# A change to a kernel

A Trainium2 kernel in raw Bass. Each change is traced through the code before it is run; then its result is given, and at the end why.

## The inputs

The reference program's inputs, by name, type and shape:

~~~text
x: int32 [8, 512]
L0_tok_emb: float32 [8000, 256]
L0_attn_global_memory: float32 [1, 16, 64, 16]
L0_attn_conv_w: float32 [256, 256, 4]
L0_attn_conv_b: float32 [256]
L0_attn_mix_w: float32 [512, 256]
L0_attn_mix_b: float32 [256]
L0_attn_out_w: float32 [256, 256]
L0_attn_out_b: float32 [256]
L0_ffn_ln_g: float32 [256]
L0_ffn_ln_b: float32 [256]
L0_ffn_w_qkv: float32 [3072, 256]
L0_ffn_w_lo: float32 [256, 1024]
L0_ffn_rt_q: float32 [2, 256]
L0_ffn_rt_kv: float32 [2, 256]
L0_ffn_qnorm_g: float32 [2, 256]
L0_ffn_cnorm_g: float32 [2, 256]
L0_ffn_null_kv: float32 [2, 2, 16, 1, 64]
L0_ffn_w_q: float32 [2, 1024, 256]
L0_ffn_w_kv: float32 [2, 2048, 256]
L0_ffn_w_out: float32 [2, 256, 1024]
L1_attn_Wq: float32 [256, 512]
L1_attn_bq: float32 [512]
L1_attn_Wk: float32 [256, 512]
L1_attn_bk: float32 [512]
L1_attn_Wv: float32 [256, 512]
L1_attn_bv: float32 [512]
L1_attn_Wg: float32 [256, 512]
L1_attn_bg: float32 [512]
L1_attn_Wo: float32 [512, 256]
L1_attn_bo: float32 [256]
L1_ffn_rw1: float32 [256, 1024]
L1_ffn_rb1: float32 [1024]
L1_ffn_rw2: float32 [1024, 8]
L1_ffn_rb2: float32 [8]
L1_ffn_ew1: float32 [8, 256, 1024]
L1_ffn_eb1: float32 [8, 1024]
L1_ffn_ew2: float32 [8, 1024, 256]
L1_ffn_eb2: float32 [8, 256]
~~~

## The kernel

This version passes the check below. Parts that the changes do not touch are left out, as marked.

~~~python
from contextlib import ExitStack
import concourse.bass as bass
from concourse import mybir
F32 = mybir.dt.float32
I32 = mybir.dt.int32
BF16 = mybir.dt.bfloat16
ALU = mybir.AluOpType
ACT = mybir.ActivationFunctionType
AX = mybir.AxisListType
P = 128
B, T, C = 8, 512, 256
NT = T // P
VOCAB = 8000
LN_EPS = 1e-5
# ... lines 15 to 17 left out
HCOL = 32
# ... lines 19 to 23 left out
class Scope:
# ... lines 25 to 32 left out
    def sb(self, name, shape, dt=F32):
        return self.ctx.enter_context(self.nc.sbuf_tensor(name, shape, dt))
    def ps(self, name, shape, dt=F32):
        return self.ctx.enter_context(self.nc.psum_tensor(name, shape, dt))
    def sem(self, name):
        s = self.ctx.enter_context(self.nc.semaphore(name))
        self.sems.append(s)
        return s
# ... lines 41 to 53 left out
        self.eng, self.sem, self.n = eng, sem, 0
    def step(self, ins):
        self.n += 1
        ins.then_inc(self.sem, 1)
        self.eng.wait_ge(self.sem, self.n)
# ... lines 59 to 68 left out
def rows(dram, b):
    return dram[bass.ds(b, 1)].rearrange("a (t p) c -> p (a t) c", p=P)
def embed(nc, d):
    with Scope(nc) as s:
# ... lines 73 to 77 left out
        added, stored = s.sem("pe_added"), s.sem("h0_stored")
# ... lines 79 to 101 left out
def layer0_attention(nc, d):
    with Scope(nc) as s:
        ident = s.sb("ident1", [P, P])
# ... lines 105 to 115 left out
        eps = s.sb("eps1", [P, 1])
        def two(name, shape, dt=F32):
            return [s.sb(f"{name}_{k}", shape, dt) for k in range(STREAMS)]
        H = two("h1t", [P, NT, C])
        ST = two("st1", [P, NT, 6])
        MV = two("mv1", [P, NT, 2])
        SD = two("sd1", [P, NT])
        RSTD = two("rstd1", [P, NT])
# ... lines 124 to 126 left out
        XP = [f[:, 0:NT * NH * HV].rearrange("p (t h s) -> p t h s", h=NH, s=HV) for f in XPF]
        XS = [f[:, 0:(NT - 1) * NH * HV].rearrange("p (t c) -> p t c", t=NT - 1) for f in XSF]
        GP = [f[:, 0:NH * HV].rearrange("p (h s) -> p h s", s=HV) for f in GPF]
# ... lines 130 to 132 left out
        AT = two("aT", [KS, NH, T], BF16)
        BT = two("bT", [KS, NH, T], BF16)
        XT = two("xT1", [P, 2, T])
        GA = SA
        OV = [a[:, :, :, :].rearrange("p h s d -> p (h s d)")[:, 0:8 * P].bitcast(F32) for a in SA]
        GT = two("gT", [KS, NH, P], BF16)
        MX = two("mx1", [P, NT, NH])
# ... lines 140 to 142 left out
        EX = two("E1", [P, 2, 1024])
        REC = two("rec1", [P, NH])
# ... lines 145 to 150 left out
        CATT = [e[:, 0, 0:4 * P].rearrange("p (c n) -> p c n", n=P) for e in EX]
        Z = [e[:, 0, 512:512 + C] for e in EX]
        GATE = [e[:, 0, 768:768 + C] for e in EX]
        MIXED = [e[:, 1, 0:C] for e in EX]
        MIXT = [e[:, 1, 256:256 + 2 * P].rearrange("p (c n) -> p c n", n=P) for e in EX]
        SC = [e[0:2 * GR, 1, 512:512 + T] for e in EX]
        PSA = [s.ps(f"psA1_{k}", [P, 2, 512]) for k in range(STREAMS)]
        PSO = [s.ps(f"psO1_{k}", [P, 512]) for k in range(STREAMS)]
        PSX = [s.ps(f"psX1_{k}", [P, 512]) for k in range(STREAMS)]
# ... lines 160 to 209 left out
        CONV, TURN, GTURN, LIMIT, SHIFT, DIFF, UNIT = 1, 4, 12, 14, 22, 23, 25
        GATES = UNIT + NH2 + 2
        SCORE = GATES + 5 * NT
        with nc.Fori(0, B // STREAMS) as pair:
            with nc.Block() as block:
# ... lines 215 to 241 left out
                def _(dve):
                    def program(k):
                        w = sig[k]
                        h, st, mv, sd, rstd, xp, gp, mx, rec = H[k], ST[k], MV[k], SD[k], RSTD[k], XP[k], GP[k], MX[k], REC[k]
                        le, lo, ls, gl, bc, z, gate, m = LE[k], LO[k], LS[k], GL[k], BC[k], Z[k], GATE[k], MIXED[k]
                        psA, psO, psX = PSA[k], PSO[k], PSX[k]
# ... lines 248 to 366 left out
                def _(act):
                    def program(k):
                        w = sig[k]
                        psA, psX, xT, catT, mixT, xp = PSA[k], PSX[k], XT[k], CATT[k], MIXT[k], XP[k]
# ... lines 371 to 431 left out
                def _(pe):
                    def program(k):
                        w = sig[k]
                        xp, xs, gp, xT, aT, bT, gT, E = XP[k], XS[k], GP[k], XT[k], AT[k], BT[k], GT[k], EX[k]
                        psA, psO, psX = PSA[k], PSO[k], PSX[k]
# ... lines 437 to 525 left out
                        def values(i):
                            u, half = i // 2, i % 2
                            kind, n = units[u]
                            pe.wait_ge(w.exp_done, i + 1)
                            if half == 0:
                                pe.wait_ge(w.bc_used, 2)
                                if u:
                                    pe.wait_ge(w.ov_ready, u)
                            if u == 1:
                                pe.wait_ge(w.xs_in, 32)
                            for c in range(8):
                                hd = 8 * half + c
                                if kind == "global":
                                    v = GPF[k][:, HV * hd:HV * hd + HCOL]
                                elif n % 2 == 0:
                                    v = XPF[k][:, HV * (NH * (n // 2) + hd):HV * (NH * (n // 2) + hd) + HCOL]
                                else:
                                    v = XSF[k][:, HV * (NH * (n // 2) + hd):HV * (NH * (n // 2) + hd) + HCOL]
                                last = nc.tensor.matmul(psO[HCOL * (hd % 4):HCOL * (hd % 4) + HCOL, P * (hd // 4):P * (hd // 4) + P],
                                                        v, E[:, i % 2, P * c:P * c + P], start=True, stop=True,
                                                        tile_position=(0, HCOL * (hd % 4)))
                            last.then_inc(w.pv_done, 1)
# ... lines 548 to 609 left out
FH, FD = 16, 64
INNER = FH * FD
HP = FH // 2
GR = 2
NW = NT - 1
NQ, NKV, CTX = 64, 256, T - P
# ... lines 616 to 622 left out
def norm_stats(dve, order, src, st, mv, mv_ready, tiles):
    for j in range(tiles):
        last = dve.bn_stats(st[:, j, :], src[:, j, :])
    order.step(last)
    for j in range(tiles):
        last = dve.bn_aggr(mv[:, j, :], st[:, j, :])
    last.then_inc(mv_ready, 1)
def route(nc, d):
    with Scope(nc) as s:
        ident = s.sb("ident_r", [P, P])
# ... lines 633 to 653 left out
        psT = s.ps("psT_r", [P, 512])
        tables_in, rows_in, cleared = s.sem("tables_in"), s.sem("rows_in"), s.sem("rows_cleared")
        dm_ready, ln_ready, exp_ready = s.sem("dm_ready"), s.sem("ln_ready"), s.sem("exp_ready_r")
        kv_ready, pos_ready, posT_psum, posT_ready, stored = [s.sem(n) for n in (
            "kv_ready", "pos_ready", "posT_psum", "posT_ready", "masks_stored")]
        dve_order = s.sem("dve_order_r")
# ... lines 660 to 737 left out
def local_attention(nc, d):
    QUADS = FH // 4
    items = [(n, f) for n in range(NT) for f in range(QUADS)]
    with Scope(nc) as s:
        ident = s.sb("ident3", [P, P])
# ... lines 743 to 749 left out
        eps = s.sb("eps3", [P, 1])
        x = s.sb("x3", [P, NT, C])
        st = s.sb("st3", [P, NT, 6])
        mv = s.sb("mv3", [P, NT, 2])
        sd = s.sb("sd3", [P, NT])
# ... lines 755 to 766 left out
        E = s.sb("E3", [P, 3, 4, 2 * P])
# ... lines 768 to 771 left out
        psT = s.ps("psT3", [P, 2, 512])
        psO = s.ps("psO3", [P, 2, 512])
# ... lines 774 to 777 left out
        S = {n: s.sem(n + "_3") for n in names}
# ... lines 779 to 796 left out
        TURN, VALUE = 2, 3
# ... lines 798 to 806 left out
        with nc.Fori(0, B) as b:
            with nc.Block() as block:
# ... lines 809 to 882 left out
                def _(act):
# ... lines 884 to 896 left out
                    for t in steps:
                        if t < N:
# ... lines 899 to 902 left out
                            for q in range(4):
                                last = nc.scalar.activation(E[:, t % 3, q, 2 * P - w:], sm[:, t % 2, q, 2 * P - w:], ACT.Exp,
                                                            bias=nm[:, t % 2, q:q + 1], scale=FD ** -0.5, accum_out=rs[:, t % 3, q:q + 1])
# ... lines 906 to 916 left out
                def _(pe):
# ... lines 918 to 950 left out
                    def scores(i):
# ... lines 952 to 957 left out
                        for q in range(4):
                            r = slice(FD * (q % 2), FD * (q % 2) + FD)
                            hp = 2 * f + q // 2
                            c0 = 256 * (q // 2) + 256 - w
# ... lines 962 to 975 left out
                    for t in steps:
# ... lines 977 to 991 left out
                        if 0 <= i < N:
# ... lines 993 to 995 left out
                            for half in range(2):
                                pe.wait_ge(et_ready, 2 * i + half + 1)
                                for c in parts:
                                    for q in (2 * half, 2 * half + 1):
                                        hd = 4 * f + q
                                        r = FD * (q % 2)
                                        last = nc.tensor.matmul(psO[r:r + FD, o, P * half:P * half + P], v[:, n - 1 + c, FD * hd:FD * hd + FD],
                                                                eT[:, i % 2, q, c, :], start=(c == parts[0]), stop=(c == 1),
                                                                tile_position=(0, r))
                            last.then_inc(o_psum, 1)
                        if t >= QUADS_DONE and (t - QUADS_DONE) % QUADS == 0:
# ... lines 1007 to 1009 left out
                            for c in range(HP):
                                last = nc.tensor.matmul(psO[:, o, 0:C], atT[:, n % 2, c, :], wlo[:, c, :], start=(c == 0), stop=(c == HP - 1))
                            last.then_inc(y_psum, 1)
            s.clear(S.values())
def grouped_attention(nc, d):
    KEYS = CTX + 1
    QW = NW * NQ
# ... lines 1017 to 1023 stand in the diff
        qg = s.sb("qg4", [P, GR, 2])
        cg = s.sb("cg4", [P, GR, 2])
        nv = s.sb("nv4", [P, GR, HP, FD])
        x = s.sb("x4", [P, NT, C])
        h = s.sb("h4", [P, NT, C])
        loc = s.sb("loc4", [P, NT, C])
        kvb = s.sb("kvb4", [P, GR, KEYS])
        pos = s.sb("pos4", [P, GR, NW])
        cnt = s.sb("cnt4", [P, GR, NW])
# ... lines 1033 to 1040 stand in the diff
        kT = s.sb("kT4", [P, HP, GR, KEYS])
        v = s.sb("v4", [P, GR, NW, INNER])
        sm = s.sb("sm4", [P, 2, KEYS])
        nm = s.sb("nm4", [P, 4])
        rs = s.sb("rs4", [P, 2, HP])
        rr = s.sb("rr4", [P, HP])
        E = s.sb("E4", [P, 4, KEYS])
# ... lines 1048 to 1054 stand in the diff
        psY = s.ps("psY4", [P, 2, 512])
        w_in, set_up = s.sem("w_in4"), s.sem("set_up4")
        names = ("h_in", "ss_ready", "nrm_ready", "u_ready", "oh_ready", "ut_psum", "uct_ready", "uqt_psum", "uqt_ready",
                 "oht_psum", "oht_ready", "q_psum", "q_ready", "k_psum", "k_ready", "v_psum", "v_ready",
                 "s_psum", "nm_ready", "e_ready", "et_psum", "et_ready", "o_psum", "o_used", "on_ready", "ot_psum", "ot_ready",
                 "og_psum", "og_ready", "y_psum", "h_ready", "stored", "dve_order")
        S = {n: s.sem(n + "_4") for n in names}
        (h_in, ss_ready, nrm_ready, u_ready, oh_ready, ut_psum, uct_ready, uqt_psum, uqt_ready, oht_psum, oht_ready,
         q_psum, q_ready, k_psum, k_ready, v_psum, v_ready, s_psum, nm_ready, e_ready, et_psum, et_ready,
         o_psum, o_used, on_ready, ot_psum, ot_ready, og_psum, og_ready, y_psum, h_ready, stored, dve_order) = S.values()
        with nc.Block() as block:
            @block.sync
            def _(sp):
# ... lines 1068 to 1076 left out
                sp.dma_start(sm[:, 0, 0:HP * GR], d["null_k"]).then_inc(w_in, 16)
# ... lines 1078 to 1084 left out
        TURN, VALUE = 2, 3
        NORM, OTURN, OUT, BACK = 4, 5, 6, 7
# ... lines 1087 to 1091 left out
        with nc.Fori(0, B) as b:
            with nc.Block() as block:
                @block.sync
                def _(sp):
                    sp.dma_start(x[:, :, :], rows(d["x1"], b)).then_inc(h_in, 16)
                    sp.dma_start(pos[:, :, :], d["pos"].rearrange("p (g b w) -> p g b w", g=GR, b=B)[:, :, bass.ds(b, 1), :]
                                 .rearrange("p g b w -> p g (b w)")).then_inc(h_in, 16)
                    for g in range(GR):
                        row = d["kvb"].rearrange("(r b) n -> r b n", b=B)[g * NW + NW - 1, bass.ds(b, 1), :]
                        sp.dma_start(kvb[:, g, 1:KEYS], row.to_broadcast([P, CTX])).then_inc(h_in, 16)
                    sp.dma_start(h[:, :, :], rows(d["h1"], b)).then_inc(h_in, 16)
                    sp.dma_start(loc[:, :, :], rows(d["loc"], b)).then_inc(h_in, 16)
                    sp.wait_ge(h_ready, NT)
                    sp.dma_start(rows(d["h2"], b), h[:, :, :]).then_inc(stored, 16)
                    sp.wait_ge(stored, 16)
                @block.vector
                def _(dve):
# ... lines 1109 to 1113 left out
                    dve.sem_inc(ss_ready, 1)
# ... lines 1115 to 1117 left out
                    for j in range(NT):
                        nc.vector.tensor_scalar(x[:, j, :], x[:, j, :], nrm[:, j:j + 1], C ** 0.5, ALU.mult, ALU.mult).then_inc(u_ready, 1)
                    for g in range(GR):
                        for w in range(NW):
                            nc.vector.tensor_scalar(oh[:, g, w, :], iota[:, :], pos[:, g, w:w + 1], None, ALU.is_equal).then_inc(oh_ready, 1)
# ... lines 1123 to 1145 left out
                    for t in steps:
                        if t < N:
# ... lines 1148 to 1155 left out
                            else:
                                nc.vector.tensor_reduce(nm[:, t % 4:t % 4 + 1], psS[:, t % 2, 0:n], AX.X, ALU.min).then_inc(nm_ready, 1)
# ... lines 1158 to 1170 left out
                        u = ended(t, NORM)
                        if u is not None:
                            order.step(nc.vector.reciprocal(rr[:, :], rs[:, u % 2, :]))
                            dve.wait_ge(o_used, HP * (u + 1))
                            nc.vector.tensor_tensor(on[:, u % 2], on[:, u % 2], rr[:, :, None].to_broadcast([P, HP, FD]),
                                                    ALU.mult).then_inc(on_ready, 1)
                        u = ended(t, OUT)
                        if u is not None:
# ... lines 1179 to 1185 stand in the diff
                            j = w + 1
                            dve.wait_ge(y_psum, w + 1)
                            order.step(nc.vector.tensor_tensor(loc[:, j, :], loc[:, j, :], psY[:, 1, C:2 * C], ALU.add))
                            order.step(nc.vector.tensor_scalar(loc[:, j, :], loc[:, j, :], cnt[:, 0, w:w + 1], None, ALU.mult))
                            nc.vector.tensor_tensor(h[:, j, :], h[:, j, :], loc[:, j, :], ALU.add).then_inc(h_ready, 1)
                    nc.vector.tensor_tensor(h[:, 0, :], h[:, 0, :], loc[:, 0, :], ALU.add).then_inc(h_ready, 1)
                @block.scalar
                def _(act):
# ... lines 1194 to 1201 stand in the diff
                        nc.scalar.copy(kT[:, hp, g, 1:KEYS], psS[:, i % 2, 0:CTX]).then_inc(k_ready, 1)
                    for i in range(GR * NW * 2):
                        act.wait_ge(v_psum, i + 1)
                        g, t, c = i // (2 * NW), i // 2 % NW, i % 2
                        nc.scalar.copy(v[:, g, t, 512 * c:512 * c + 512], psT[:, i % 2, :]).then_inc(v_ready, 1)
                    for t in steps:
                        if t < N:
                            w, g, hp = items[t]
# ... lines 1210 to 1221 left out
                        if 0 <= i < N:
# ... lines 1223 to 1226 left out
                            nc.scalar.copy(eT[:, i % 2, 0:n], psT[:, i % 2, 0:n]).then_inc(et_ready, 1)
                        u = ended(t, OTURN)
                        if u is not None:
# ... lines 1230 to 1232 left out
                            nc.scalar.copy(oT[:, u % 2].rearrange("p c n -> p (c n)"), psY[:, 0, :]).then_inc(ot_ready, 1)
                @block.tensor
                def _(pe):
                    pe.wait_ge(u_ready, NT)
                    for c in range(2):
                        for j in range(NW):
                            last = nc.tensor.transpose(psS[:, c, P * j:P * j + P], x[:, j, P * c:P * c + P], ident[:, :])
                        last.then_inc(ut_psum, 1)
                    pe.wait_ge(oh_ready, GR * NW)
                    for g in range(GR):
# ... lines 1243 to 1254 stand in the diff
                    for i in range(GR * HP):
                        g, hp = i // HP, i % HP
                        if i >= 2:
                            pe.wait_ge(q_ready, i - 1)
                        for c in range(2):
                            last = nc.tensor.matmul(psY[:, i % 2, 0:QW], wq[:, g, c, P * hp:P * hp + P], uqT[:, g, c, :],
                                                    start=(c == 0), stop=(c == 1))
# ... lines 1262 to 1276 left out
                    pe.wait_ge(q_ready, GR * HP)
                    pe.wait_ge(k_ready, GR * HP)
                    pe.wait_ge(v_ready, GR * NW * 2)
                    pe.wait_ge(oht_ready, 1)
                    for t in steps:
# ... lines 1282 to 1313 left out
                            last.then_inc(ot_psum, 1)
                        u = ended(t, OUT)
                        if u is not None:
                            pe.wait_ge(ot_ready, u + 1)
                            if u >= 1:
                                pe.wait_ge(og_ready, u)
                            if u >= GR and u % GR == 0:
# ... lines 1321 to 1328 stand in the diff
                            pe.wait_ge(og_ready, u + 1)
                            for g in range(GR):
                                last = nc.tensor.matmul(psY[:, 1, C:2 * C], ohT[:, g, u // GR, :], og[:, g, :], start=(g == 0), stop=(g == GR - 1))
                            last.then_inc(y_psum, 1)
            s.clear(S.values())
D1 = 512
DC = D1 // P
HID = 1024
HC = HID // P
NE, CAP = 8, 1024
NTILE = B * NT
ROWS_E = CAP // P
def layer1_attention(nc, d):
    HG = 4
    with Scope(nc) as s:
        ident = s.sb("ident5", [P, P])
# ... lines 1345 to 1355 left out
        eps = s.sb("eps5", [P, 1])
        def two(name, shape):
            return [s.sb(f"{name}_{k}", shape) for k in range(STREAMS)]
        H = two("h5", [P, NT, C])
        ST = two("st5", [P, NT, 6])
        MV = two("mv5", [P, NT, 2])
        SD = two("sd5", [P, NT])
        RSTD = two("rstd5", [P, NT])
        X = two("x5", [P, NT, C])
        XT = two("xT5", [P, 2, T])
        QKT = two("qkT5", [P, 2, DC, T])
        HT = [q[:, :, :, :].rearrange("p a c t -> p (a c) t") for q in QKT]
        V = two("v5", [P, NT, D1])
        GATE = two("gate5", [P, NT, D1])
        SM = two("sm5", [P, NT, P])
        MX = two("mx5", [P, NT])
        NM = two("nm5", [P, NT])
        RS = two("rs5", [P, NT])
        EX = two("E5", [P, NT, P])
        ET = two("eT5", [P, NT, P])
        AT = two("aT5", [P, NT - 1, 3 * P])
        OG = two("og5", [P, 2, D1])
        OGT = two("ogT5", [P, 2, DC, P])
        LGT = two("lgT5", [P, T])
        LG = two("lg5", [P, NT, NE])
        PSA = [s.ps(f"psA5_{k}", [P, 2, 512]) for k in range(STREAMS)]
        PSX = [s.ps(f"psX5_{k}", [P, 512]) for k in range(STREAMS)]
        PSO = [s.ps(f"psO5_{k}", [P, 512]) for k in range(STREAMS)]
        w_in = s.sem("w_in5")
# ... lines 1385 to 1388 left out
        class Signals:
            def __init__(self, k):
                (self.h_in, self.mv_ready, self.sd_ready, self.xn_ready, self.xt_psum, self.xt_ready, self.qk_psum,
# ... lines 1392 to 1395 left out
                 self.dve_order) = self.all = [s.sem(f"{n}_5_{k}") for n in names]
# ... lines 1397 to 1418 left out
        TURN, QK, DIAG, VG = 1, 3, 11, 12
# ... lines 1420 to 1422 left out
        NORM = MIX + 3 * NT + 1
        TURN2 = NORM + 1
        HIDDEN = TURN2 + 2
        LOGITS = HIDDEN + HC
        with nc.Fori(0, B // STREAMS) as pair:
            with nc.Block() as block:
                @block.sync
                def _(sp):
                    def program(k):
                        w, b = sig[k], pair * STREAMS + k
                        yield 0
                        sp.dma_start(H[k][:, :, :], rows(d["h2"], b)).then_inc(w.h_in, 16)
# ... lines 1435 to 1444 stand in the diff
                    def program(k):
                        w = sig[k]
                        h, x, rstd, v, gate, sm, mx, E, rs, og = H[k], X[k], RSTD[k], V[k], GATE[k], SM[k], MX[k], EX[k], RS[k], OG[k]
                        psA, psX, psO = PSA[k], PSX[k], PSO[k]
                        order = Chain(dve, w.dve_order)
                        def scaled(n):
                            dve.wait_ge(w.sd_ready, n)
                            order.step(nc.vector.reciprocal(rstd[:, :], SD[k][:, :]))
                            dve.wait_ge(w.mv_ready, n)
                            for j in range(NT):
                                nc.vector.tensor_scalar(x[:, j, :], h[:, j, :], MV[k][:, j, 0:1], rstd[:, j:j + 1],
                                                        ALU.subtract, ALU.mult).then_inc(w.xn_ready, 1)
                        def value_or_gate(i):
# ... lines 1458 to 1461 left out
                            nc.vector.tensor_tensor(dst, psA[:, i % 2, :], bvg[:, D1 * a:D1 * a + D1], ALU.add).then_inc(w.vg_used, 1)
# ... lines 1463 to 1474 left out
                        nc.vector.tensor_scalar(NM[k][:, :], mx[:, :], -D1 ** -0.5, None, ALU.mult).then_inc(w.nm_ready, 1)
# ... lines 1476 to 1480 left out
                        nc.vector.tensor_tensor(E[:, :, :], E[:, :, :], rs[:, :, None].to_broadcast([P, NT, P]), ALU.mult).then_inc(w.en_ready, 1)
                        for i in range(3, 2 * NT):
                            yield from value_or_gate(i)
                        for j in range(NT):
# ... lines 1485 to 1489 left out
                            nc.vector.tensor_tensor(og[:, j % 2, :], psO[:, :], gate[:, j, :], ALU.mult).then_inc(w.og_ready, 1)
# ... lines 1491 to 1507 left out
                def _(act):
                    def program(k):
                        w = sig[k]
                        xT, psA, psX, psO = XT[k], PSA[k], PSX[k], PSO[k]
                        yield 0
                        act.wait_ge(w.mv_ready, 1)
                        nc.scalar.activation(SD[k][:, :], MV[k][:, :, 1], ACT.Sqrt, bias=eps[:, 0:1]).then_inc(w.sd_ready, 1)
                        for c in range(2):
                            yield TURN + c + 0.5
                            act.wait_ge(w.xt_psum, c + 1)
                            nc.scalar.copy(xT[:, c, :], psX[:, :]).then_inc(w.xt_ready, 1)
                        for i in range(2 * DC):
                            yield QK + i + 0.5
                            act.wait_ge(w.qk_psum, i + 1)
                            nc.scalar.activation(QKT[k][:, i // DC, i % DC, :], psA[:, i % 2, :], ACT.Identity, bias=bqk[:, i:i + 1]).then_inc(w.qk_ready, 1)
# ... lines 1523 to 1530 left out
                        nc.scalar.copy(ET[k][:, :, :], psX[:, :].rearrange("p (t q) -> p t q", q=P)).then_inc(w.et_ready, 1)
                        for i in range(NT - 1):
# ... lines 1533 to 1535 left out
                            nc.scalar.copy(AT[k][:, i, 0:n], psA[:, i % 2, 0:n]).then_inc(w.a_ready, 1)
# ... lines 1537 to 1539 left out
                        for j in range(NT):
                            yield MIX + 3 * j + 1.5
                            act.wait_ge(w.ogt_psum, j + 1)
                            nc.scalar.copy(OGT[k][:, j % 2], psX[:, :].rearrange("p (c q) -> p c q", q=P)).then_inc(w.ogt_ready, 1)
# ... lines 1544 to 1559 left out
                def _(pe):
                    def program(k):
                        w = sig[k]
                        x, xT, qkT, aT, v, E, og, ogT = X[k], XT[k], QKT[k], AT[k], V[k], EX[k], OG[k], OGT[k]
                        psA, psX, psO = PSA[k], PSX[k], PSO[k]
# ... lines 1565 to 1618 left out
                        def mix(i):
                            if i:
                                pe.wait_ge(w.og_ready, i)
                            else:
                                pe.wait_ge(w.et_ready, 1)
                            for j in range(i):
                                c0 = P * (i - j - 1)
                                nc.tensor.matmul(psO[:, :], aT[:, j, c0:c0 + P], v[:, j, :], start=(j == 0), stop=False)
                            nc.tensor.matmul(psO[:, :], ET[k][:, i, :], v[:, i, :], start=(i == 0), stop=True).then_inc(w.o_psum, 1)
                        yield MIX
                        mix(0)
                        for j in range(NT):
                            yield MIX + 3 * j + 1
                            pe.wait_ge(w.og_ready, j + 1)
# ... lines 1633 to 1650 left out
                        for i in range(HC):
                            yield HIDDEN + i
                            pe.wait_ge(w.xt_ready, 4)
                            if i >= 2:
                                pe.wait_ge(w.hid_ready, i - 1)
                            for c in range(2):
                                last = nc.tensor.matmul(psA[:, i % 2, :], rw1[:, c, P * i:P * i + P], xT[:, c, :], start=(c == 0), stop=(c == 1))
                            last.then_inc(w.hid_psum, 1)
                        yield LOGITS
                        pe.wait_ge(w.hid_ready, HC)
                        for c in range(HC):
                            r = HCOL * (c % HG)
                            last = nc.tensor.matmul(psO[r:r + HCOL, :], rw2[:, c, :], HT[k][:, c, :], start=(c < HG), stop=(c >= HC - HG),
                                                    tile_position=(0, r))
# ... lines 1665 to 1672 left out
def experts(nc, d):
    with Scope(nc) as so:
        put = so.sb("put", [P, 2, NTILE], I32)
# ... lines 1676 to 1680 left out
def dispatch(nc, d, put, get, prob):
    with Scope(nc) as s:
# ... lines 1683 to 1686 left out
        hx = s.sb("hx6", [P, NTILE, C])
# ... lines 1688 to 1690 left out
        zero = s.sb("zero6", [P, NTILE])
        cum = s.sb("cum6", [P, NTILE, NE])
        posn = s.sb("posn6", [P, NTILE, NE])
        v = s.sb("v6", [P, 2, NTILE])
        fi = s.sb("fi6", [P, 2, NTILE])
        ex = s.sb("ex6", [P, NTILE])
        ps1 = s.sb("ps1_6", [P, NTILE])
        keep = s.sb("keep6", [P, NTILE])
# ... lines 1699 to 1728 stand in the diff
                rk = rank[:, None, :].to_broadcast([P, NTILE, NE])
                for c in range(2):
                    order.step(nc.vector.tensor_reduce(v[:, c, :], lg[:, :, :], AX.X, ALU.max))
                    order.step(nc.vector.tensor_tensor(tmp[:, :, :], lg[:, :, :], bc(v[:, c, :]), ALU.is_equal))
                    order.step(nc.vector.tensor_tensor(tmp[:, :, :], tmp[:, :, :], rk, ALU.mult))
                    order.step(nc.vector.tensor_reduce(fi[:, c, :], tmp[:, :, :], AX.X, ALU.max))
                    order.step(nc.vector.tensor_tensor(mk[:, c], rk, bc(fi[:, c, :]), ALU.is_equal))
                    if c == 0:
                        order.step(nc.vector.scalar_tensor_tensor(out=lg[:, :, :], in0=mk[:, 0], scalar=TAKEN, in1=lg[:, :, :],
                                                                  op0=ALU.mult, op1=ALU.add))
                nc.vector.tensor_tensor(m[:, :, :], mk[:, 0], mk[:, 1], ALU.add).then_inc(m_ready, 1)
                nc.vector.tensor_tensor(ex[:, :], v[:, 1, :], v[:, 0, :], ALU.subtract).then_inc(dlt_ready, 1)
                dve.wait_ge(ex_ready, 1)
# ... lines 1742 to 1744 left out
                dve.wait_ge(pref_psum, 1)
# ... lines 1746 to 1751 left out
                for c in range(2):
                    order.step(nc.vector.tensor_tensor(tmp[:, :, :], posn[:, :, :], mk[:, c], ALU.mult))
                    order.step(nc.vector.tensor_reduce(row[:, :], tmp[:, :, :], AX.X, ALU.add))
                    order.step(nc.vector.tensor_scalar(keep[:, :], row[:, :], float(CAP), None, ALU.is_lt))
                    order.step(nc.vector.tensor_tensor(prob[:, c, :], prob[:, c, :], keep[:, :], ALU.mult))
                    order.step(nc.vector.tensor_scalar(row[:, :], row[:, :], float(CAP - 1), None, ALU.min))
                    order.step(nc.vector.tensor_scalar(fl[:, :], fi[:, c, :], -float(CAP), float(NE * CAP), ALU.mult, ALU.add))
                    order.step(nc.vector.tensor_tensor(row[:, :], row[:, :], fl[:, :], ALU.add))
# ... lines 1760 to 1775 stand in the diff
            def _(pe):
                pe.wait_ge(m_ready, 1)
                mm = m[:, :, :].rearrange("p t e -> p (t e)")
                nc.tensor.matmul(psP[:, 0, 0:NTILE * NE], tri[:, :], mm, start=True, stop=True)
# ... lines 1780 to 1793 stand in the diff
        w1 = s.sb("w1_7", [P, 2, 2, HID])
        w2 = s.sb("w2_7", [P, 2, HC, C])
        b1 = s.sb("b1_7", [P, 2, HC])
        b2 = s.sb("b2_7", [P, 2, C])
        xT = s.sb("xT7", [P, 2, 2, 512])
        hT = s.sb("hT7", [P, 2, HC, 512])
        eo = s.sb("eo7", [P, 2, ROWS_E, C])
        psA = s.ps("psA7", [P, 4, 512])
        psX = s.ps("psX7", [P, 2, 512])
        psO = s.ps("psO7", [P, 2, 512])
        w_in = s.sem("w_in7")
        names = ("in0", "in1", "xt_psum", "xt_ready", "hid_psum", "hid_ready", "eo_psum", "eo_ready", "stored")
        S = {n: s.sem(n + "_7") for n in names}
        in0, in1, xt_psum, xt_ready, hid_psum, hid_ready, eo_psum, eo_ready, stored = S.values()
        with nc.Block() as block:
            @block.sync
# ... lines 1810 to 1844 stand in the diff
                        pe.wait_ge(xt_ready, 2 * i + 2)
                        for n in range(HC):
# ... lines 1847 to 1853 stand in the diff
                            turn(i + 1)
                        pe.wait_ge(hid_ready, HC * (i + 1))
                        for t in range(4):
                            q = 4 * i + t
# ... lines 1858 to 1864 stand in the diff
                def _(act):
                    def turned(i):
                        for c in range(2):
                            act.wait_ge(xt_psum, 2 * i + c + 1)
                            if i >= 2:
                                act.wait_ge(hid_psum, HC * (i - 1))
                            nc.scalar.copy(xT[:, i % 2, c, :], psX[:, c, :]).then_inc(xt_ready, 1)
                    turned(0)
                    for i, (k, r) in enumerate(blocks):
                        for n in range(HC):
# ... lines 1875 to 1881 stand in the diff
                def _(dve):
# ... lines 1883 to 1889 stand in the diff
        h = s.sb("h8", [P, NTILE, C])
        y = s.sb("y8", [P, 2, NTILE, C])
        h_in, summed, stored = s.sem("h_in_8"), s.sem("summed_8"), s.sem("stored_8")
        order_sem = s.sem("dve_order_8")
        got = [s.kept_sem(f"rows_in_8_{b}") for b in range(B)]
        with nc.Block() as block:
            @block.gpsimd
            def _(pool):
                for t in range(NTILE):
                    for c in range(2):
                        pool.indirect_dma_start(y[:, c, t, :], None, d["eo"][:, :],
                                                bass.IndirectOffsetOnAxis(get[:, c, t:t + 1], 0)).then_inc(got[t // NT], 16)
            @block.vector
            def _(dve):
                dve.wait_ge(h_in, 16 * B)
                order = Chain(dve, order_sem)
                for b in range(B):
# ... lines 1907 to 1911 left out
                    for t in range(NT * b, NT * b + NT):
                        last = nc.vector.scalar_tensor_tensor(out=h[:, t, :], in0=y[:, 1, t, :], scalar=prob[:, 1, t:t + 1], in1=h[:, t, :],
                                                              op0=ALU.mult, op1=ALU.add)
                    last.then_inc(summed, 1)
            @block.sync
            def _(sp):
                for b in range(B):
                    sp.dma_start(h[:, NT * b:NT * b + NT, :], d["h3"][b].rearrange("(t p) c -> p t c", p=P)).then_inc(h_in, 16)
                for b in range(B):
# ... lines 1921 to 1927 stand in the diff
def build(nc, d):
    embed(nc, d)
    layer0_attention(nc, d)
    route(nc, d)
    local_attention(nc, d)
    grouped_attention(nc, d)
    layer1_attention(nc, d)
    experts(nc, d)
def _constants():
# ... lines 1937 to 1946 left out
    step = 1
# ... lines 1948 to 1965 left out
    logk = np.full((P, 1), np.log(min(NKV * 9 / 8, CTX)), f)
    logk[:ROW_KV] = np.log(min(NQ * 9 / 8, P))
    for g in range(GR):
        for w in range(NW):
            r = ROW_KV + g * B * NW + w * B
            valid[r:r + B, P * (w + 1):] = 0
    more = {"tri": (p[:, None] < p[None, :]).astype(f), "rank": np.broadcast_to(np.arange(NE, 0, -1, dtype=f), (P, NE)),
# ... lines 1973 to 1979 stand in the diff
    more["sel"] = sel.reshape(P, 2, 1024)
    return {**more, "pe": pe, "circ": circ.astype(f), "wgt": wgt.astype(f), "ident": np.eye(P, dtype=f)}
def kernel(**inputs):
    import numpy as np
    import concourse.bacc as bacc
    from concourse.bass_utils import run_bass_kernel_spmd as run
    a = {k: np.asarray(v) for k, v in inputs.items()}
# ... lines 1987 to 2022 left out
~~~

## The check

Each version is built for the chip and then run in the instruction-level simulator with its race detector on. The run must end, and the outputs must be finite and agree with the reference within bounds. A version can fail by a data race, a semaphore race, a deadlock, NaN or inf, wrong values, a read of memory that it has not written, or a refusal by the build. The simulator fills memory that was never written with NaN and refuses most reads of bytes that still belong to an earlier tile.

## Change 1, to the kernel above

~~~diff
--- before.py
+++ after.py
@@ -1017,7 +1017,7 @@
     items = [(w, g, hp) for w in range(NW) for g in range(GR) for hp in range(HP)]
     with Scope(nc) as s:
         ident = s.sb("ident4", [P, P])
-        iota = s.sb("iota4", [P, NQ])
+        iota = s.sb("iota4", [P, 2 * NQ])
         wq = s.sb("wq4", [P, GR, 2, INNER])
         wkv = s.sb("wkv4", [P, GR, 2, 2 * INNER])
         wout = s.sb("wout4", [P, GR, HP, C])
@@ -1033,8 +1033,8 @@
         sq = s.sb("sq4", [P, C])
         ss = s.sb("ss4", [P, NT])
         nrm = s.sb("nrm4", [P, NT])
-        oh = s.sb("oh4", [P, GR, NW, NQ])
-        ohT = s.sb("ohT4", [NQ, GR, NW, P])
+        oh = s.sb("oh4", [P, GR, NW, 2 * NQ])
+        ohT = s.sb("ohT4", [P, GR, NW, P])
         ucT = s.sb("ucT4", [P, GR, 2, CTX])
         uqT = s.sb("uqT4", [P, GR, 2, QW])
         qbd = s.sb("qbd4", [P, GR, HP, NW, P])
@@ -1048,7 +1048,7 @@
         eT = s.sb("eT4", [P, 2, CTX])
         on = s.sb("on4", [P, 2, HP, FD])
         oT = s.sb("oT4", [P, 2, HP // 2, P])
-        og = s.sb("og4", [NQ, 2, C])
+        og = s.sb("og4", [P, 2, C])
         psS = s.ps("psS4", [P, 2, 512])
         psT = s.ps("psT4", [P, 2, 512])
         psO = s.ps("psO4", [P, 2, 512])
@@ -1179,7 +1179,7 @@
                             dve.wait_ge(og_psum, u + 1)
                             if u >= 2:
                                 dve.wait_ge(y_psum, u // 2)
-                            nc.vector.tensor_copy(og[:, u % 2, :], psY[0:NQ, 1, 0:C]).then_inc(og_ready, 1)
+                            nc.vector.tensor_copy(og[:, u % 2, :], psY[:, 1, 0:C]).then_inc(og_ready, 1)
                         u = ended(t, BACK)
                         if u is not None and u % GR == GR - 1:
                             w = u // GR
@@ -1194,8 +1194,8 @@
                     act.wait_ge(ss_ready, 1)
                     nc.scalar.activation(nrm[:, :], ss[:, :], ACT.Sqrt).then_inc(nrm_ready, 1)
                     act.wait_ge(oht_psum, 1)
-                    nc.scalar.copy(ohT[:, 0].rearrange("p w n -> p (w n)"), psO[0:NQ, 0, 0:NW * P])
-                    nc.scalar.copy(ohT[:, 1].rearrange("p w n -> p (w n)"), psO[0:NQ, 1, 0:NW * P]).then_inc(oht_ready, 1)
+                    nc.scalar.copy(ohT[:, 0].rearrange("p w n -> p (w n)"), psO[:, 0, 0:NW * P])
+                    nc.scalar.copy(ohT[:, 1].rearrange("p w n -> p (w n)"), psO[:, 1, 0:NW * P]).then_inc(oht_ready, 1)
                     for i in range(GR * HP):
                         g, hp = i // HP, i % HP
                         act.wait_ge(k_psum, i + 1)
@@ -1243,12 +1243,12 @@
                         for c in range(2):
                             for w in range(NW):
                                 c0 = QW * c + NQ * w
-                                last = nc.tensor.matmul(psT[:, g, c0:c0 + NQ], x[:, w + 1, P * c:P * c + P], oh[:, g, w, :],
+                                last = nc.tensor.matmul(psT[:, g, c0:c0 + NQ], x[:, w + 1, P * c:P * c + P], oh[:, g, w, 0:NQ],
                                                         start=True, stop=True)
                         last.then_inc(uqt_psum, 1)
                     for g in range(GR):
                         for w in range(NW):
-                            last = nc.tensor.transpose(psO[0:NQ, g, P * w:P * w + P], oh[:, g, w, :], ident[:, :])
+                            last = nc.tensor.transpose(psO[:, g, P * w:P * w + P], oh[:, g, w, :], ident[:, :])
                     last.then_inc(oht_psum, 1)
                     pe.wait_ge(uqt_ready, GR)
                     pe.wait_ge(uct_ready, 2)
@@ -1321,8 +1321,9 @@
                                 pe.wait_ge(h_ready, u // GR)
                             for c in range(HP // 2):
                                 for a in range(2):
-                                    last = nc.tensor.matmul(psY[0:NQ, 1, 0:C], oT[:, u % 2, c, NQ * a:NQ * a + NQ], wout[:, u % GR, 2 * c + a, :],
-                                                            start=(c == 0 and a == 0), stop=(c == HP // 2 - 1 and a == 1))
+                                    last = nc.tensor.matmul(psY[NQ * a:NQ * a + NQ, 1, 0:C], oT[:, u % 2, c, NQ * a:NQ * a + NQ],
+                                                            wout[:, u % GR, 2 * c + a, :], start=(c == 0), stop=(c == HP // 2 - 1),
+                                                            tile_position=(0, NQ * a))
                             last.then_inc(og_psum, 1)
                         u = ended(t, BACK)
                         if u is not None and u % GR == GR - 1:
@@ -1435,10 +1436,13 @@
                         yield NORM
                         sp.wait_ge(w.h_ready, NT)
                         sp.dma_start(rows(d["h3"], b), H[k][:, :, :]).then_inc(w.stored, 16)
+                        yield TURN2
+                        sp.wait_ge(w.xn_ready, 2 * NT)
+                        sp.dma_start(rows(d["x3"], b), X[k][:, :, :]).then_inc(w.stored, 16)
                         yield LOGITS + 2
                         sp.wait_ge(w.lg_ready, 1)
                         sp.dma_start(d["lg"][:, bass.ds(b, 1)], LG[k][:, None, :, :]).then_inc(w.stored, 16)
-                        sp.wait_ge(w.stored, 32)
+                        sp.wait_ge(w.stored, 48)
                     side_by_side(program)
                 @block.vector
                 def _(dve):
@@ -1699,30 +1703,22 @@
         row = s.sb("row6", [P, NTILE])
         fl = s.sb("fl6", [P, NTILE])
         psP = s.ps("psP6", [P, 2, 512])
-        st = s.sb("st6", [P, NTILE, 6])
-        mv = s.sb("mv6", [P, NTILE, 2])
-        sd = s.sb("sd6", [P, NTILE])
-        eps = s.sb("eps6", [P, 1])
-        in_, x_in, m_ready, pref_psum, ex_ready, sd_ready, var_ready, x_ready, put_ready, order_sem, dlt_ready = [s.sem(n + "_6") for n in (
-            "tables_in", "x_in", "m_ready", "pref_psum", "ex_ready", "sd_ready", "var_ready", "x_ready", "put_ready",
-            "dve_order", "dlt_ready")]
+        in_, m_ready, pref_psum, ex_ready, put_ready, order_sem, dlt_ready = [s.sem(n + "_6") for n in (
+            "tables_in", "m_ready", "pref_psum", "ex_ready", "put_ready", "dve_order", "dlt_ready")]
+        x_in = [s.sem(f"x_in{b}_6") for b in range(B)]
         sent = s.kept_sem("rows_sent")
         with nc.Block() as block:
             @block.sync
             def _(sp):
-                for b in range(B):
-                    sp.dma_start(hx[:, NT * b:NT * b + NT, :], d["h3"][b].rearrange("(t p) c -> p t c", p=P)).then_inc(x_in, 16)
                 for o, i in ((lg[:, :, :], d["lg"].rearrange("p b t e -> p (b t) e")), (tri[:, :], d["tri"]), (rank[:, :], d["rank"])):
                     sp.dma_start(o, i).then_inc(in_, 16)
-                sp.wait_ge(in_, 48)
+                for b in range(B):
+                    sp.dma_start(hx[:, NT * b:NT * b + NT, :], d["x3"][b].rearrange("(t p) c -> p t c", p=P)).then_inc(x_in[b], 16)
             @block.vector
             def _(dve):
                 order = Chain(dve, order_sem)
                 nc.vector.memset(ones[:, :], 1.0)
                 nc.vector.memset(zero[:, :], 0.0)
-                nc.vector.memset(eps[:, :], LN_EPS)
-                dve.wait_ge(x_in, 16 * B)
-                norm_stats(dve, order, hx, st, mv, var_ready, NTILE)
                 dve.wait_ge(in_, 48)
                 def bc(a):
                     return a[:, :, None].to_broadcast([P, NTILE, NE])
@@ -1760,16 +1756,10 @@
                     order.step(nc.vector.tensor_copy(get[:, c, :], row[:, :]))
                     order.step(nc.vector.tensor_scalar(fl[:, :], keep[:, :], -float(2 * NE * CAP), float(2 * NE * CAP), ALU.mult, ALU.add))
                     order.step(nc.vector.tensor_tensor(row[:, :], row[:, :], fl[:, :], ALU.add))
-                    order.step(nc.vector.tensor_copy(put[:, c, :], row[:, :]))
-                dve.sem_inc(put_ready, 1)
-                dve.wait_ge(sd_ready, 1)
-                order.step(nc.vector.reciprocal(sd[:, :], sd[:, :]))
-                for t in range(NTILE):
-                    nc.vector.tensor_scalar(hx[:, t, :], hx[:, t, :], mv[:, t, 0:1], sd[:, t:t + 1], ALU.subtract, ALU.mult).then_inc(x_ready, 1)
+                    nc.vector.tensor_copy(put[:, c, :], row[:, :]).then_inc(put_ready, 1)
+                    dve.wait_ge(put_ready, c + 1)
             @block.scalar
             def _(act):
-                act.wait_ge(var_ready, 1)
-                nc.scalar.activation(sd[:, :], mv[:, :, 1], ACT.Sqrt, bias=eps[:, 0:1]).then_inc(sd_ready, 1)
                 act.wait_ge(dlt_ready, 1)
                 nc.scalar.activation(ex[:, :], ex[:, :], ACT.Exp).then_inc(ex_ready, 1)
             @block.tensor
@@ -1780,14 +1770,16 @@
                 nc.tensor.matmul(psP[:, 1, 0:NTILE * NE], ones[:, :], mm, start=True, stop=True).then_inc(pref_psum, 1)
             @block.gpsimd
             def _(pool):
-                pool.wait_ge(put_ready, 1)
-                for t in range(NTILE):
-                    pool.wait_ge(x_ready, t + 1)
-                    for c in range(2):
+                for c in range(2):
+                    pool.wait_ge(put_ready, c + 1)
+                    for t in range(NTILE):
+                        if c == 0 and t % NT == 0:
+                            pool.wait_ge(x_in[t // NT], 16)
                         pool.indirect_dma_start(d["disp"][:, :], bass.IndirectOffsetOnAxis(put[:, c, t:t + 1], 0), hx[:, t, :], None,
                                                 bounds_check=NE * CAP - 1, oob_is_err=False).then_inc(sent, 16)
                 pool.wait_ge(sent, 32 * NTILE)
 def expert_layers(nc, d):
+    TURN = 4
     with Scope(nc) as s:
         ident = s.sb("ident7", [P, P])
         xd = s.sb("xd7", [P, 2, ROWS_E, C])
@@ -1810,35 +1802,41 @@
             def _(sp):
                 sp.dma_start(ident[:, :], d["ident"]).then_inc(w_in, 16)
                 sp.wait_ge(w_in, 16)
-        blocks = [(k, r) for k in range(2) for r in range(2)]
-        with nc.Fori(0, NE // 2) as pair:
+        blocks = [(k, r) for k in range(TURN) for r in range(2)]
+        with nc.Fori(0, NE // TURN) as group:
             with nc.Block() as block:
                 @block.sync
                 def _(sp):
-                    for k, sem in ((0, in0), (1, in1)):
-                        e = pair * 2 + k
+                    def load(k):
+                        e, m, sem = group * TURN + k, k % 2, (in0, in1)[k % 2]
+                        if k >= 2:
+                            sp.wait_ge(eo_ready, ROWS_E * (k - 1))
                         def of(t):
                             return t[bass.ds(e, 1)]
-                        sp.dma_start(xd[:, k], of(d["disp"].rearrange("(e n) c -> e n c", e=NE)).rearrange("a (t p) c -> p (a t) c", p=P)).then_inc(sem, 16)
-                        sp.dma_start(w1[:, k], of(d["ew1"]).rearrange("a (c p) n -> p (a c) n", p=P)).then_inc(sem, 16)
-                        sp.dma_start(b1[:, k], of(d["eb1"]).rearrange("a p n -> p (a n)")).then_inc(sem, 16)
-                        sp.dma_start(w2[:, k], of(d["ew2"]).rearrange("a (c p) n -> p (a c) n", p=P)).then_inc(sem, 16)
-                        sp.dma_start(b2[:, k], of(d["eb2"]).to_broadcast([P, C])).then_inc(sem, 16)
-                    for k in range(2):
+                        sp.dma_start(xd[:, m], of(d["disp"].rearrange("(e n) c -> e n c", e=NE)).rearrange("a (t p) c -> p (a t) c", p=P)).then_inc(sem, 16)
+                        sp.dma_start(w1[:, m], of(d["ew1"]).rearrange("a (c p) n -> p (a c) n", p=P)).then_inc(sem, 16)
+                        sp.dma_start(b1[:, m], of(d["eb1"]).rearrange("a p n -> p (a n)")).then_inc(sem, 16)
+                        sp.dma_start(w2[:, m], of(d["ew2"]).rearrange("a (c p) n -> p (a c) n", p=P)).then_inc(sem, 16)
+                        sp.dma_start(b2[:, m], of(d["eb2"]).to_broadcast([P, C])).then_inc(sem, 16)
+                    load(0)
+                    load(1)
+                    for k in range(TURN):
                         sp.wait_ge(eo_ready, ROWS_E * (k + 1))
-                        sp.dma_start(d["eo"].rearrange("(e n) c -> e n c", e=NE)[bass.ds(pair * 2 + k, 1)].rearrange("a (t p) c -> p (a t) c", p=P),
-                                     eo[:, k]).then_inc(stored, 16)
-                    sp.wait_ge(stored, 32)
+                        if k + 2 < TURN:
+                            load(k + 2)
+                        sp.dma_start(d["eo"].rearrange("(e n) c -> e n c", e=NE)[bass.ds(group * TURN + k, 1)].rearrange("a (t p) c -> p (a t) c", p=P),
+                                     eo[:, k % 2]).then_inc(stored, 16)
+                    sp.wait_ge(stored, 16 * TURN)
                 @block.tensor
                 def _(pe):
                     def turn(i):
                         k, r = blocks[i]
-                        pe.wait_ge(in0 if k == 0 else in1, 80)
+                        pe.wait_ge((in0, in1)[k % 2], 80 * (k // 2 + 1))
                         for c in range(2):
                             if i:
                                 pe.wait_ge(xt_ready, 2 * (i - 1) + c + 1)
                             for t in range(4):
-                                last = nc.tensor.transpose(psX[:, c, P * t:P * t + P], xd[:, k, 4 * r + t, P * c:P * c + P], ident[:, :])
+                                last = nc.tensor.transpose(psX[:, c, P * t:P * t + P], xd[:, k % 2, 4 * r + t, P * c:P * c + P], ident[:, :])
                             last.then_inc(xt_psum, 1)
                     turn(0)
                     for i, (k, r) in enumerate(blocks):
@@ -1847,7 +1845,7 @@
                             if i * HC + n >= 4:
                                 pe.wait_ge(hid_ready, i * HC + n - 3)
                             for c in range(2):
-                                last = nc.tensor.matmul(psA[:, n % 4, :], w1[:, k, c, P * n:P * n + P], xT[:, i % 2, c, :],
+                                last = nc.tensor.matmul(psA[:, n % 4, :], w1[:, k % 2, c, P * n:P * n + P], xT[:, i % 2, c, :],
                                                         start=(c == 0), stop=(c == 1))
                             last.then_inc(hid_psum, 1)
                         if i + 1 < len(blocks):
@@ -1858,7 +1856,7 @@
                             if q >= 2:
                                 pe.wait_ge(eo_ready, q - 1)
                             for n in range(HC):
-                                last = nc.tensor.matmul(psO[:, q % 2, 0:C], hT[:, i % 2, n, P * t:P * t + P], w2[:, k, n, :],
+                                last = nc.tensor.matmul(psO[:, q % 2, 0:C], hT[:, i % 2, n, P * t:P * t + P], w2[:, k % 2, n, :],
                                                         start=(n == 0), stop=(n == HC - 1))
                             last.then_inc(eo_psum, 1)
                 @block.scalar
@@ -1875,7 +1873,7 @@
                             act.wait_ge(hid_psum, i * HC + n + 1)
                             if i >= 2:
                                 act.wait_ge(eo_psum, 4 * (i - 1))
-                            nc.scalar.activation(hT[:, i % 2, n, :], psA[:, n % 4, :], ACT.Relu, bias=b1[:, k, n:n + 1]).then_inc(hid_ready, 1)
+                            nc.scalar.activation(hT[:, i % 2, n, :], psA[:, n % 4, :], ACT.Relu, bias=b1[:, k % 2, n:n + 1]).then_inc(hid_ready, 1)
                         if i + 1 < len(blocks):
                             turned(i + 1)
                 @block.vector
@@ -1883,7 +1881,9 @@
                     for q in range(4 * len(blocks)):
                         k, t = q // ROWS_E, q % ROWS_E
                         dve.wait_ge(eo_psum, q + 1)
-                        nc.vector.tensor_tensor(eo[:, k, t, :], psO[:, q % 2, 0:C], b2[:, k, :], ALU.add).then_inc(eo_ready, 1)
+                        if k >= 2 and t == 0:
+                            dve.wait_ge(stored, 16 * (k - 1))
+                        nc.vector.tensor_tensor(eo[:, k % 2, t, :], psO[:, q % 2, 0:C], b2[:, k % 2, :], ALU.add).then_inc(eo_ready, 1)
             s.clear(S.values())
 def combine(nc, d, get, prob):
     with Scope(nc) as s:
@@ -1921,7 +1921,7 @@
                     sp.wait_ge(summed, b + 1)
                     sp.dma_start(d["out"][b].rearrange("(t p) c -> p t c", p=P), h[:, NT * b:NT * b + NT, :]).then_inc(stored, 16)
                 sp.wait_ge(stored, 16 * B)
-SCRATCH = {"h0": (B, T, C), "h1": (B, T, C), "x1": (B, T, C), "loc": (B, T, C), "h2": (B, T, C), "h3": (B, T, C),
+SCRATCH = {"h0": (B, T, C), "h1": (B, T, C), "x1": (B, T, C), "loc": (B, T, C), "h2": (B, T, C), "h3": (B, T, C), "x3": (B, T, C),
            "s": (B, 2 * GR, T), "kvb": (NROW, CTX), "pos": (P, NROW), "lg": (P, B, NT, NE),
            "disp": (NE * CAP, C), "eo": (NE * CAP, C)}
 SCRATCH_KIND = "ExternalOutput"
@@ -1973,7 +1973,7 @@
             "mask": np.where(allowed, 0, NEG).astype(f), "cos": np.cos(freqs),
             "sin": np.stack([-np.sin(freqs), np.sin(freqs)], axis=2), "valid": valid,
             "mneg": np.where(valid > 0, 0, NEG).astype(f), "logk": logk,
-            "iota": np.broadcast_to(np.arange(NQ, dtype=f), (P, NQ))}
+            "iota": np.broadcast_to(np.tile(np.arange(NQ, dtype=f), 2), (P, 2 * NQ))}
     sel = np.zeros((P, NH, P), f)
     for hd in range(NH):
         sel[3 * hd:3 * hd + 3, hd] = 1
~~~

### Trace

1. Hunks in the diff's order.
   - `iota4` widens to [P,128], `oh4` to [P,2,3,128], `ohT4` and `og4` go from 64 to 128 partitions.
   - The `og` copy reads all of `psY[:, 1, 0:C]`. The `ohT` copies read all of `psO` banks 0 and 1.
   - The `uqT` matmul uses `oh[..., 0:NQ]`. The `oh` transpose writes 128 partitions.
   - The OUT matmuls are split into two column tiles, `psY[NQ*a:NQ*a+NQ, 1, 0:C]`.
   - layer1 stores `X[k]` to new DRAM `x3`; the `stored` total goes from 32 to 48.
   - dispatch drops its norm, loads `x3` under eight `x_in[b]` semaphores, increments `put_ready` once per choice, and scatters choice by choice.
   - expert_layers runs four experts per trip on two slots (`k % 2`), reloads inside the trip, and adds a DVE wait on `stored`.
   - SCRATCH gains `x3`; the `iota` table is tiled twice.

2. Is the split OUT sum complete? For a=0, c=0..1.. up to HP//2-1=3, partitions 0-63 accumulate with start at c=0 and stop at c=3. For a=1, the same on partitions 64-127. Both groups are open in bank 1 at once, but `has_written` is cleared per bank × 32-partition quadrant, so quadrants 0-1 and 2-3 are independent. The tile positions (0,0) and (0,64) match the output start partitions.

3. Does the back product add the halves? `oh` row values repeat at q and q+64, because iota is tiled. The transpose gives `ohT[q]` = `ohT[q+64]`, so contracting 128 partitions of `ohT` with `og` gives onehot·(half0+half1). That is the old sum. Every `og` partition is written by the full copy before `og_ready`. The matmul `uqT` keeps 64 columns at c0 = 192c+64w, as before. The transpose destination, 3×128 = 384 fp32 columns, fits a bank. The load line for `iota` is left out; the table and tile shapes agree.

4. Is `x3` the right data? `scaled` writes (h − mean)·rstd with `xn_ready` increments of NT per call. The store waits `2 * NT` = 8, the end of the second call, whose input is the h that goes to `h3`. Dispatch used to compute the same formula on `h3`. Yield order NORM, TURN2 = NORM+1, LOGITS+2 rises. Three stores on `stored` make 48, waited only as a total, so no partial value is used.

5. dispatch, removed waits. `sp.wait_ge(in_, 48)` goes; DVE itself waits `in_` 48, and PE reads `tri` after `m_ready`, which DVE increments later. `var_ready`, `sd_ready` and `x_ready` lose both sides. Pool waits `x_in[t // NT]` at t=0,4,...,28 in the c=0 pass, one DMA per semaphore, so each 16 is unambiguous. `put_ready` 1 then 2: DVE waits c+1 after each copy, so `row` is not overwritten early. `sent` totals 64 DMAs × 16 = 1024 = 32·NTILE.

6. expert_layers, loads. load(0) on in0 and load(1) on in1 give 80 each. load(2) waits `eo_ready` 8, the last output of expert 0, which follows PE's use of `w1`, `w2`, `xd` slot 0, ACT's use of `b1`, and DVE's of `b2`. PE's waits for in0 ≥ 80 (turn 0, turn 1) precede that, and turn 4 wants 160 with all ten DMAs counted. load(3) waits 16 and behaves likewise on in1. These loads are clean.

7. Is there a cycle? turn(4) is called at i=3 and needs load(2), which needs only `eo_ready` 8 from block 1. turn(6) at i=5 needs load(3), which needs 16 from block 3. DVE at q=16 needs store 0, issued after `eo_ready` 8 and load(2). No cycle appears.

8. expert_layers, stores. Both slots' stores use one semaphore: `eo[:, k % 2]).then_inc(stored, 16)`. DVE now waits at q=16 (k=2, t=0): `dve.wait_ge(stored, 16 * (k - 1))`, so 16. Can something other than store 0 supply it?
   - SP after store 0 goes to k=1: wait `eo_ready` 16, load(3) (wait 16, already met), then store 1, with no wait on `stored` between.
   - `eo_ready` reaches 16 at q=15, just before DVE's q=16 wait. DVE also waits `eo_psum` 17, which nothing ties to SP.
   - So store 1's increments are unordered with the wait for 16, and store 0's completion is not required before store 1 is issued.

9. Does same-queue issue order close it? The Trainium skill's DMA page says completion is not FIFO per issuing engine, each of up to 16 engines posts its own +1, and two in-flight DMAs sharing a semaphore can let a wait pass early. A mix of store 0 and store 1 increments can therefore reach 16 while part of store 0 still reads `eo[:, 0]`, which q=16 overwrites.

10. Middle and last trip. k=3, q=24 waits 32; store 2 is issued once `eo_ready` is 24, reached at q=23, again without a wait on `stored`. The same ambiguity holds with store 2 against store 1. The final `sp.wait_ge(stored, 16 * TURN)` = 64 is a total and sound. The consequent overwrite of `eo` is also a possible data race, but its root is the ambiguous wait.

11. Weighing. The grouped, layer1 and dispatch edits hold on the printed lines. The intermediate waits on `stored` in expert_layers can be met by increments of different stores, with no ordering line between. The race detector is expected to report that wait as a semaphore race, ahead of any wrong value.

Verdict before the run: it fails with a semaphore race (chance of passing: 12 in 100).

### Result

The version failed with a semaphore race.

~~~text
SemaphoreRace: DVE (I-8984) waits for semaphore $248 stored_7 >= 16, which can be met by SP (I-8120) (incremented it to 16) and also by SP (I-8142) (incremented it to 32): on hardware the wait may pass after either.
~~~

## Trying a fix

Steps 8 and 9 found it. DVE (I-8984) is the q=16 wait on `stored_7`, $248, for 16; SP (I-8120) and SP (I-8142), leaving it at 16 and 32, are stores 0 and 1. Each store needs ordering after its predecessor's increments; step 10's wait for 32 likewise.

~~~diff
--- before.py
+++ after.py
@@ -1825,4 +1825,6 @@
                         if k + 2 < TURN:
                             load(k + 2)
+                        if k:
+                            sp.wait_ge(stored, 16 * k)
                         sp.dma_start(d["eo"].rearrange("(e n) c -> e n c", e=NE)[bass.ds(group * TURN + k, 1)].rearrange("a (t p) c -> p (a t) c", p=P),
                                      eo[:, k % 2]).then_inc(stored, 16)
~~~

Store 1 now follows the 16 increments that q=16 counts, and store 2 follows the 32 that q=24 counts, so neither can stand in for an earlier store. Issued stores complete without help from another engine, so the new waits should close no cycle, and both reloads still precede them. No semaphore or buffer is added, and the final total stays 64. The main risk is a second fault, hidden until now, in the other hunks or left-out lines. Chance of passing: 87 in 100.

The patched version passed the check.

The check finds no further fault behind the semaphore race; the patched version was not run on a chip. The patch cures both partial waits and keeps the change, but gives up the overlap of stores. "Each store needs ordering after its predecessor's increments" is too wide: store 3 needs `eo_ready` 32, which lies behind the q=24 wait, so its wait for 48 adds needless order.

## Why change 1 failed

A wait for a count is safe from a further increment ordered after the wait, or after the increments that it counts; store 1 had neither order against the q=16 wait and store 0. The message names the two stores, and the Trainium skill's DMA page describes how two DMAs in flight on one semaphore let a wait pass early. DVE could overwrite `eo[:, 0]` while store 0 still reads it, so a chip would be exposed too (not run). Before the change each slot had one store per trip, and only the total, 32, was awaited.

The trace in hindsight. The verdict was right. Step 8 decided it, by finding no wait on `stored` between stores 0 and 1, and step 9 rightly refused queue order as protection. One clause of step 8 is false: `eo_psum` 17 is tied to SP, because it comes from block 4, whose `turn(4)` waits for `in0` at 160 and so for load(2). SP issues load(2) before store 0, so this does not order the q=16 wait against store 1, and the conclusion stands. Step 1 is also wrong that the `ohT` copies read all of `psO` banks 0 and 1: they read all 128 partitions, but only columns 0 to 383 of each bank, which the transposes write. The result settles the q=16 wait. The like fault at q=24 in step 10 is not named by the message, but the code supports it. The patched version lacks it, as it lacks the possible overwrite of `eo`. Step 4 rests on left-out lines for the second `scaled` call and its input; the patched version keeps that code and passes the check.

To carry over. When a change reuses store buffers within a loop trip, check each partial wait on the store semaphore: if a store that the wait does not count can be issued before that wait passes, give the slots separate semaphores, or order the later store after the wait or after the increments that the wait counts.
